# Graph layer with two edge types: message sums, ReLU, residual, normalisation

A Trainium2 kernel in Tile, and a series of changes to it. Each change is traced through the code, then its result is given.

The kernel multiplies the node features by the weights on TensorE, keeps the products as three bf16 pieces in `m3`, and also writes them to `table` in DRAM. The first `NW` windows of `WN` = 160 nodes sum their messages by matmuls with one-hot matrices (`ranks`, `sums`), and the remaining nodes go in blocks of 128 through `gathered`, which fetches rows of `table` by indirect DMA. `close` adds the pieces, applies ReLU, adds the residual and normalises. `Plan.add` records for each operation which buffer keys it reads and writes, and `plan.run` orders the operations by these dependencies and by their due times. `counts` collects how many edges each group matched; a matmul with `ones` adds them up, and if the total differs from `E`, `sums_over_all` computes everything again.

## The inputs

The reference program's inputs, by name, type and shape:

~~~text
x: float32 [6250, 128]
src: int32 [100000]
dst: int32 [100000]
edge_type_2: int32 [100000]
L0_gnn_W_data: float32 [128, 128]
L0_gnn_b_data: float32 [128]
L0_gnn_W_control: float32 [128, 128]
L0_gnn_b_control: float32 [128]
L0_gnn_W_self: float32 [128, 128]
L0_gnn_b_self: float32 [128]
~~~

## The kernel

This version passes the check below. Parts that the changes do not touch are left out, as marked.

~~~python
from contextlib import ExitStack
from math import prod
import concourse.bass as bass
import concourse.tile as tile
from concourse import mybir
from concourse.bass import ds
from concourse.masks import make_identity
from concourse._compat import with_exitstack
F32 = mybir.dt.float32
BF16 = mybir.dt.bfloat16
I32 = mybir.dt.int32
AF = mybir.ActivationFunctionType
ALU = mybir.AluOpType
AX = mybir.AxisListType
SP = mybir.EngineType.SP
ACT = mybir.EngineType.Activation
PSUM = bass.MemoryType.PSUM
DRAM = bass.MemoryType.DRAM
P = 128
D = 128
D3 = 3 * D
N = 6250
E = 100000
NB = 49
NP = NB * P
EPS = 1e-05
BAD = 1e6
WN = 160
KT = 21
WIN = KT * P
GROUPS = [1, 2] + [4] * 6 + [2]
NW = sum(GROUPS)
R = 32
W4 = WN - P
NT = 2 * NB
NS = 25
LIST = 64
EL = 6
BASE = 128.0
NGB = -(-(N - NW * WN) // P)
GT = [-(-(min(P, N - NW * WN - P * i) * 17) // P) + 1 for i in range(NGB)]
GB = 4
NBD = -(-(NW + NGB) // 16) * 16
RH = 4
RL = E // (125 * RH)
class Buf:
    def __init__(self, plan, pool, shape, dtype, name, bufs=1, room=None):
        self.pool, self.shape, self.dtype, self.name, self.bufs, self.room = (
            pool, shape, dtype, name, bufs, room)
        plan.rings.setdefault(name, []).append(self)
        self.users, self.keys, self.tile = [], {}, None
    @property
    def t(self):
        if self.tile is None:
            if self.room is None:
                self.tile = self.pool.tile(self.shape, self.dtype, name=self.name, bufs=self.bufs)
            else:
                p, *dims = self.shape
                t = self.pool.tile([p, self.room], self.dtype, name=self.name, bufs=self.bufs)
                names = "abcd"[: len(dims)]
                sizes = dict(zip(names, dims))
                self.tile = t[:, : prod(dims)].rearrange(
                    f"p ({' '.join(names)}) -> p {' '.join(names)}", **sizes)
        return self.tile
class Op:
    __slots__ = ("alts", "due", "lat", "deps", "after", "left", "ready", "start", "end", "out",
                 "index", "engine")
    def __init__(self, alts, due, lat):
        self.alts, self.due, self.lat = alts, due, lat
        self.deps, self.after, self.out = [], [], []
class Plan:
    HOP = {"PE": 0.22, "ACT": 0.15, "DVE": 0.11, "POOL": 0.12, "SP": 0.12}
    OTHER = 0.5
    def __init__(self):
        self.ops, self.rings = [], {}
    def add(self, engine, dur, fn, due, r=(), w=(), lat=0.0):
        alts = engine if isinstance(engine, list) else [(engine, dur, fn)]
        op = Op(alts, due, lat)
        op.index = len(self.ops)
        self.ops.append(op)
        deps = set()
        for items, writes in ((r, False), (w, True)):
            for item in items:
                b, key = item if isinstance(item, tuple) else (item, None)
                for k, (ws, rs) in b.keys.items():
                    if key is None or k is None or k == key:
                        deps.update(ws)
                        if writes:
                            deps.update(rs)
                if writes and key is None:
                    b.keys = {}
                ws, rs = b.keys.setdefault(key, ([], []))
                if writes:
                    b.keys[key] = ([op], [])
                else:
                    rs.append(op)
                if not b.users or b.users[-1] is not op:
                    b.users.append(op)
        deps.discard(op)
        op.deps = list(deps)
        return op
    def since(self, op, engine):
        return op.ready + (0.0 if op.alts[0][0] == engine else self.OTHER)
    def run(self):
# ... lines 105 to 124 left out
        def offer(op):
            for e, _, _ in op.alts:
                lists.setdefault(e, []).append(op)
                free.setdefault(e, 0.0)
# ... lines 129 to 133 left out
        while len(order) < n:
            best = None
            for e, cand in lists.items():
                if not cand:
                    continue
                t0 = max(free[e], min(self.since(op, e) for op in cand))
                if best is not None and t0 > best[0]:
                    continue
# ... lines 142 to 154 left out
            for o in op.out:
                if op in o.deps:
                    same = op.lat == 0 and all(a == e for a, _, _ in o.alts)
                    o.ready = max(o.ready, op.end + (0.0 if same else op.lat + self.HOP[e]))
                    o.left -= 1
                if op in o.after:
                    o.ready = max(o.ready, op.start)
                    o.left -= 1
                if not o.left:
# ... lines 164 to 182 left out
def split(n, parts):
    return [n // parts + (i < n % parts) for i in range(parts)]
@with_exitstack
def kernel_body(ctx, tc, x, xt, edges, w, bias, out):
    nc = tc.nc
    const = ctx.enter_context(tc.tile_pool(name="const", bufs=1))
    total = const.tile([1, 1], I32, name="total")
    with ExitStack() as main:
        sums_over_windows(main, tc, x, xt, edges, w, bias, out, total)
    matched = nc.values_load(total[0:1, 0:1])
    with tc.If(matched != E), ExitStack() as rest:
        sums_over_all(rest, tc, x, xt, edges, w, bias, out)
def dve(cols, rate=1.04):
    return 0.07 + cols * rate / 1000
def act(cols):
    return 0.055 + cols / 1200
def sums_over_windows(ctx, tc, x, xt, edges, w, bias, out, total):
    nc = tc.nc
    V, A, G, T, S = nc.vector, nc.scalar, nc.gpsimd, nc.tensor, nc.sync
    dram = ctx.enter_context(tc.tile_pool(name="dram", bufs=1, space=DRAM))
    const = ctx.enter_context(tc.tile_pool(name="consts", bufs=1))
    work = ctx.enter_context(tc.tile_pool(name="work", bufs=2))
    ps = ctx.enter_context(tc.tile_pool(name="ps", bufs=1, space=PSUM))
    ctx.enter_context(tc.manual_schedule())
    plan = Plan()
    add = plan.add
    table = dram.tile([NT * P, D3], BF16, name="table")
    packed = dram.tile([len(GROUPS), 2, P, NT], BF16, name="packed")
    def B(pool, shape, dtype, name, bufs=1, room=None):
        return Buf(plan, pool, shape, dtype, name, bufs, room)
    def C(shape, dtype, name):
        return Buf(plan, const, shape, dtype, name, 1)
    T0 = 36.0
    TW = 13.0
    LAT = 0.1
    r0 = C([125, RH, 1], I32, "r0")
    add("SP", 0.1, lambda: S.dma_start(
        r0.t, edges.rearrange("(p h k) c -> p h (k c)", p=125, h=RH)[:, :, 1:2]), -10.0, w=[r0],
        lat=4.0)
    w_sb = C([D, D3], F32, "w_sb")
    b1 = C([1, D3], F32, "b1")
    add("ACT", 0.1, lambda: A.dma_start(w_sb.t, w), 0.0, [], [w_sb], lat=2.5)
    add("ACT", 0.1, lambda: A.dma_start(b1.t, bias), 0.0, [], [b1], lat=2.5)
    iota_f = C([P, P], F32, "iota_f")
    add("POOL", 0.4, lambda: G.iota(iota_f.t, pattern=[[1, P]], base=0, channel_multiplier=0,
                                    allow_small_or_imprecise_dtypes=True), 0.0, w=[iota_f])
    pid = C([P, 1], F32, "pid")
    add("POOL", 0.2, lambda: G.iota(pid.t, pattern=[[0, 1]], base=0, channel_multiplier=1,
                                    allow_small_or_imprecise_dtypes=True), 0.0, w=[pid])
    def vec(due, cols, fn, r, w, rate=1.04):
        return add("DVE", dve(cols, rate), fn, due, r, w)
    bound_f = C([P, NBD], F32, "bound_f")
    vec(0.1, NW, lambda: V.tensor_scalar_mul(bound_f.t[:, :NW], iota_f.t[:, :NW], float(WN)),
        [iota_f], [(bound_f, 0)])
    vec(0.1, NBD - NW, lambda: V.tensor_scalar(bound_f.t[:, NW:], iota_f.t[:, : NBD - NW], float(P),
                                          float(NW * WN), op0=ALU.mult, op1=ALU.add),
        [iota_f], [(bound_f, 1)])
    ones = C([P, 1], F32, "ones")
    vec(0.1, 1, lambda: V.memset(ones.t, 1.0), [], [ones])
    ident = C([P, P], F32, "ident")
    vec(0.2, P, lambda: V.tensor_scalar(ident.t, iota_f.t[:, :P], pid.t, None, op0=ALU.is_equal),
        [iota_f, pid], [ident])
    bound_p = C([NBD, 1], F32, "bound_p")
# ... lines 246 to 253 left out
    vec(6, LIST, lambda: V.tensor_copy(iota_b.t, iota_f.t[:, :LIST]), [iota_f], [iota_b])
    iota1_b = C([P, WN], BF16, "iota1_b")
    vec(3, P, lambda: V.tensor_scalar_add(iota1_b.t[:, :P], iota_f.t, 1.0), [iota_f],
        [(iota1_b, 0)])
# ... lines 258 to 262 left out
    vec(4, P, lambda: V.tensor_scalar(ltri_f.t, iota_f.t[:, :P], pid.t, None, op0=ALU.is_gt),
        [iota_f, pid], [ltri_f])
    ltri = C([P, P], BF16, "ltri")
    vec(6, P, lambda: V.tensor_copy(ltri.t, ltri_f.t), [ltri_f], [ltri])
    tri = C([P, P], BF16, "tri")
    tri_f = C([P, P], F32, "tri_f")
    vec(4, P, lambda: V.scalar_tensor_tensor(tri_f.t, ident.t, BASE, ltri_f.t, op0=ALU.mult,
                                             op1=ALU.add), [ident, ltri_f], [tri_f])
    vec(4, P, lambda: V.tensor_copy(tri.t, tri_f.t), [tri_f], [tri])
    rest = C([P, P], BF16, "rest")
    vec(4, P, lambda: V.tensor_scalar(rest.t, tri_f.t, -1.0, 1.0, op0=ALU.mult, op1=ALU.add),
        [tri_f], [rest])
    fold = C([3 * R, R], F32, "fold")
    vec(30, R, lambda: V.tensor_add(fold.t, ident.t[: 3 * R, 0:R], ident.t[: 3 * R, R : 2 * R]),
        [ident], [fold])
    vec(30, R, lambda: V.tensor_add(fold.t, fold.t, ident.t[: 3 * R, 2 * R : 3 * R]),
        [ident, fold], [fold])
    minus = C([P, P], BF16, "minus")
    vec(1.5, P, lambda: V.tensor_scalar_mul(minus.t, ident.t, -1.0), [ident], [minus])
    wbase = C([P, NW], I32, "wbase")
    add("POOL", 0.2, lambda: G.iota(wbase.t, pattern=[[WN, NW]], base=-1, channel_multiplier=0),
        0.3, w=[wbase])
    one3 = C([P, P], BF16, "one3")
    vec(0.3, P, lambda: V.memset(one3.t, 0.0), [], [one3], 0.3)
    for i in range(3):
        vec(0.3, P, lambda i=i: V.memset(one3.t[R * i : R * i + 1, :], 1.0), [], [one3], 0.3)
    counts = C([P, len(GROUPS) + NGB], F32, "counts")
    vec(2, 1, lambda: V.memset(counts.t, 0.0), [], [counts])
    low = lambda: B(ps, [P, 512], F32, "vt", 1)
    begun = C([125, RH, NBD], F32, "begun")
    r0f = C([125, RH], F32, "r0f")
    vec(0.3, 1, lambda: V.tensor_copy(r0f.t, r0.t[:, :, 0]), [r0], [r0f])
    sh0 = [125, RH, NBD]
    vec(0.3, RH * NBD, lambda: V.tensor_tensor(
        begun.t, bound_f.t[:125, None, :].to_broadcast(sh0), r0f.t[:, :, None].to_broadcast(sh0),
        op=ALU.is_gt), [r0f, bound_f], [begun])
    row_ps = low()
    def count_rows():
        for h in range(RH):
            T.matmul(row_ps.t[:NBD, 0:1], begun.t[:, h, :], ones.t[:125], start=h == 0,
                     stop=h == RH - 1)
    add("PE", 0.3, count_rows, 0.4, [begun, ones], [row_ps])
    row_f = C([NBD, 1], F32, "row_f")
    vec(0.5, 1, lambda: V.tensor_scalar(row_f.t, row_ps.t[:NBD, 0:1], -1.0, 0.0, op0=ALU.add,
                                        op1=ALU.max), [row_ps], [row_f])
    row_i = C([NBD, 1], I32, "row_i")
    vec(0.5, 1, lambda: V.tensor_copy(row_i.t, row_f.t), [row_f], [row_i])
    er = C([NBD, RL, 3], I32, "er")
    add("POOL", 1.0, lambda: G.indirect_dma_start(
        out=er.t.rearrange("p k c -> p (k c)"), out_offset=None,
        in_=edges.rearrange("(p k) c -> p (k c)", k=RL),
        in_offset=bass.IndirectOffsetOnAxis(ap=row_i.t[:, 0:1], axis=0)),
        0.5, [row_i], [er], lat=3.5)
    dst_f = C([NBD, RL], F32, "dst_f")
    less = C([NBD, RL], BF16, "less")
# ... lines 318 to 329 left out
    first = C([1, NBD], I32, "first")
    tops = [(0, NW, E - WIN)] + [(NW + i, NW + i + 1, E - nt * P) for i, nt in enumerate(GT)]
    for a, b, top in tops:
        vec(0.9, b - a, lambda a=a, b=b, top=top: V.tensor_scalar_min(
            first.t[:, a:b], first_ps.t[:1, a:b], float(top)), [first_ps], [(first, a)])
    def load_edges(b, n, out_, due, buf, key, engine):
        def fn():
            eng, typ = (S, SP) if engine == "SP" else (A, ACT)
            if b:
                at = nc.values_load(
                    first.t[0:1, b : b + 1], engines=(typ,), min_val=0, max_val=E - n,
                    skip_runtime_bounds_check_because="it counts edges and is held to E - n")
                src = edges[ds(at, n), :]
            else:
                src = edges[:n, :]
            eng.dma_start(out_(), src.rearrange("(p k) c -> p k c", k=n // P))
        add(engine, 1.0 if b else 0.1, fn, due, [first] if b else [], [(buf, key)], lat=2.0)
    left = C([1, D3], F32, "left")
    mid = C([1, D3], BF16, "mid")
# ... lines 349 to 355 left out
    add("ACT", 0.4, lambda: A.copy(brows.t[R : R + 1], mid.t), 0.6, [mid], [(brows, 1)])
    evict = lambda o, src, cols, due, r, w, lat=0.0: add(
        [("ACT", act(cols), lambda: A.copy(o(), src())),
         ("DVE", dve(cols), lambda: V.tensor_copy(o(), src()))], None, None, due, r, w, lat)
    copy = lambda o, src, cols, due, r, w: add(
        [("ACT", 0.1 + cols / 1000, lambda: A.copy(o(), src())),
# ... lines 362 to 368 left out
    CH = 4
    XC = 4 * WN
    MS = 1.3
    DQ = 10
    chunks = {}
    m3_key = lambda g: [(m3, (min(g, NS - 1), i)) for i in range(3)]
    for q in range(NS):
# ... lines 376 to 379 left out
        if c not in chunks:
            n = min(CH, NB - c * CH) * P
            chunks[c] = xa = B(work, [D, n], F32, "xc", 3, XC)
            e = ("ACT", A) if c == 1 else ("SP", S)
            add(e[0], 0.1, lambda xa=xa, c=c, n=n, e=e: e[1].dma_start(
                xa.t, xt[:, c * CH * P : c * CH * P + n]), due - 5, [], [xa], lat=3.0)
        xa = chunks[c]
        mp = B(ps, [P, 512], F32, *(("a", 2) if q % 5 > 2 else ("g", 3)))
        for i, b in enumerate(bs):
            def product(i=i, b=b, c=c, xa=xa, mp=mp, q=q):
                o = mp.t[:, 256 * i : 256 * i + 256]
                at = (b - c * CH) * P
                T.matmul(o, xa.t[:, at : at + P], w_sb.t[:, : 2 * D], start=i == 0, stop=False,
                         skip_group_check=True)
                T.matmul(o, one3.t, brows.t[:, : 2 * D], start=False, stop=q < DQ,
                         skip_group_check=True)
# ... lines 396 to 414 left out
                def less_(mp=mp, ts=ts, i=i, nb=nb):
                    for h in range(nb):
                        T.matmul(mp.t[:, 256 * h : 256 * h + 256], minus.t,
                                 m3.t[:, ts.start + 2 * h : ts.start + 2 * h + 2,
                                      i * D : (i + 1) * D],
                                 start=False, stop=i == 1, skip_group_check=True)
                add("PE", 0.11 * nb, less_, d + 0.6, [minus, (m3, (q, i))], [mp])
        if q % 2 or q == NS - 1:
            t0 = 4 * (q - q % 2)
            add("SP", 0.1, lambda t0=t0, t1=ts.stop: S.dma_start(
                tv[:, t0:t1, :], m3.t[:, t0:t1, :]), due + 8, m3_key(q) + m3_key(q - q % 2),
                [(table_b, q)], lat=4.5)
    def own(o, lhs, n):
        qs = [(j, min(R, n - R * j)) for j in range(-(-n // R))]
        for j, m in qs:
            T.matmul(o(j, m), lhs(j, m), w_sb.t[:, 2 * D :], start=False, stop=False,
                     skip_group_check=True)
        for j, m in qs:
            T.matmul(o(j, m), one3.t[:, :m], brows.t[:, 2 * D :], start=False, stop=False,
                     skip_group_check=True)
    def close(tag, n0, step, rows, sums_a, block, due):
        nw = len(sums_a)
        nb = nw + bool(block)
        m0 = rows
        xr = B(work, [P, nb, D], F32, "xr" + tag, 2, (5 if tag == "" else 1) * D)
        h = xr
        pick = lambda ap: ap[n0 : n0 + nw * step, :].rearrange("(b p) f -> p b f", p=step)[:m0]
        late = m3_key(6)
        add("SP", 0.1, lambda: S.dma_start(xr.t[:m0, :nw, :], pick(x)), due - 20, late,
            [(xr, ("x", k)) for k in range(nw)], lat=2.5)
        mb = R * len(block)
        if block:
            xb = B(work, [D, len(block), W4], F32, "xb", 2, 4 * W4)
            b0, b1_ = block[0][0] - P, block[-1][0] + R
            for j, (at, _) in enumerate(block):
                add("SP", 0.1, lambda at=at, j=j: S.dma_start(
                    xr.t[R * j : R * j + R, nw, :], x[at : at + R, :]), due - 20, late,
                    [(xr, ("x", nw + j))], lat=2.5)
            add("SP", 0.1, lambda: S.dma_start(
                xb.t, xt[:, b0:b1_].rearrange("d (b p) -> d b p", p=WN)[:, :, P:]), due - 20, late,
                [xb], lat=2.5)
            f = low()
            def mms():
                o = lambda j, m: f.t[R * j : R * j + R, :D]
                for j, (_, bs) in enumerate(block):
                    T.matmul(o(j, R), fold.t, bs.t, start=True, stop=False, skip_group_check=True)
                own(o, lambda j, m: xb.t[:, j, :], mb)
            add("PE", 0.6, mms, due, [xb, w_sb, one3, brows, fold] + [b for _, b in block], [f])
        mv = B(work, [P, nb, 2], F32, "mv" + tag, 2, 10)
        for k in range(nb):
            if k < nw:
                a, da = sums_a[k]
                m = m0
                s = B(work, [P, D], F32, "s", 3)
                vec(da, D3 + 70, lambda a=a, s=s, m=m: V.tensor_reduce(
                    s.t[:m], a.t[:m, :D3].rearrange("p (c d) -> p d c", c=3), axis=AX.X,
                    op=ALU.add), [a], [s])
                keys = [("x", k)]
                got, src = s, lambda s=s, m=m: s.t[:m]
            else:
                da, m = due + 1, mb
                keys = [("x", nw + j) for j in range(len(block))]
                got, src = f, lambda f=f, m=m: f.t[:m, :D]
            vec(da, D + 70, lambda src=src, k=k, m=m: V.scalar_tensor_tensor(
                h.t[:m, k, :], src(), 0.0, xr.t[:m, k, :], op0=ALU.max, op1=ALU.add),
                [got] + [(xr, key) for key in keys], [(h, ("a", k))] + [(h, key) for key in keys])
            st = B(work, [P, 6], F32, "st", 4)
            add("DVE", 0.28, lambda k=k, st=st, m=m: V.bn_stats(st.t[:m], h.t[:m, k, :]), da + 1,
# ... lines 483 to 487 left out
        due2 = due + 2
        parts = [(slice(0, nb), m0)] if not block or mb == m0 else [
            (slice(0, nw), m0), (slice(nw, nb), mb)]
        for c, m in parts:
# ... lines 492 to 509 left out
        for k in range(nb):
# ... lines 511 to 517 left out
            add([("ACT", 0.39, fa), ("DVE", 0.26, fv)], None, None, due2 + 1,
                [nm, mv, rstd, (h, ("a", k))], [(h, ("n", k))])
        add("SP", 0.1, lambda: S.dma_start(pick(out), h.t[:m0, :nw, :]), due2 + 2,
            [(h, ("n", k)) for k in range(nw)], [], lat=2.0)
        for j, (at, _) in enumerate(block):
            add("SP", 0.1, lambda at=at, j=j: S.dma_start(
                out[at : at + R, :], h.t[R * j : R * j + R, nw, :]), due2 + 2,
                [(h, ("n", nw))], [], lat=2.0)
    def ranks(gi, w0, nw, when, step, engines):
        nh = (nw + 1) // 2
# ... lines 528 to 537 left out
        F = lambda name, dt=F32: B(work, [P, KT, nw], dt, name, 1, rm)
# ... lines 539 to 542 left out
        vec(when, n, lambda: V.tensor_sub(wr(rel), win.t[:, :, :, 1],
                                          wbase.t[:, w0 : w0 + nw, None].to_broadcast(sh)),
            [win, wbase], [rel])
        vec(when, n, lambda: V.tensor_single_scalar(lows.t, rel.t, WN + 0.5, op=ALU.is_lt),
            [rel], [lows])
        vec(when, n, lambda: V.scalar_tensor_tensor(
            inside.t, rel.t, 0.5, lows.t, op0=ALU.is_ge, op1=ALU.mult,
            accum_out=counts.t[:, gi : gi + 1]), [rel, lows], [inside, (counts, gi)])
        vec(when, n, lambda: V.tensor_single_scalar(wr(cb), win.t[:, :, :, 0], 7,
                                                    op=ALU.arith_shift_right), [win], [cb])
# ... lines 553 to 576 left out
        for ci in range(4):
            hot, k0, k1 = hots[ci], ks[ci], ks[ci + 1]
            for k in range(k0, k1):
                due = when + 2 + step * k
                vec(due - (2.0 if k else 0.5), nw * NT, lambda k=k, hot=hot, k0=k0: V.tensor_tensor(
                    hot.t[:, k - k0].rearrange("p w (c d) -> p w c d", d=2),
# ... lines 583 to 586 left out
                def mm(wt, k, start, stop, hot=hot, k0=k0):
                    m = hot.t[:, k - k0].rearrange("p w c -> p (w c)")
                    for j in range(4):
                        T.matmul(acc.t[R * j : R * j + R, : nw * NT], wt.t[:, R * j : R * j + R],
                                 m, start=start, stop=stop, skip_group_check=True)
                add("PE", nw * NT / 2400, lambda k=k, mm=mm: mm(tri, k, k == 0, k == KT - 1), due,
                    [(hot, k), tri], [acc])
                vec(due, nw * NT, lambda k=k: V.tensor_reduce(
                    slot.t[:, k, :], acc.t[:, : nw * NT].rearrange("p (w c) -> p w c", c=NT),
                    axis=AX.X, op=ALU.max), [acc], [(slot, k)]).lat = 2 * LAT
                if k < KT - 1:
                    add("PE", nw * NT / 2400, lambda k=k, mm=mm: mm(rest, k, False, False), due,
                        [(hot, k), rest], [acc])
            dc = when + 3 + step * k1
            m = (k1 - k0) * nw
            c = slice(k0 * nw, k1 * nw)
# ... lines 603 to 618 left out
            def scatter(k0=k0, k1=k1, two=two, hot=hot):
                for k in range(k0, k1):
                    for i in range(nw):
                        q = 64 * (i % 2)
                        T.matmul(vv()[q : q + 64, i // 2, :],
                                 two.t[:, (k - k0) * nw + i].rearrange("p f r -> p (f r)"),
                                 hot.t[:, k - k0, i, :], start=k == 0 and i < 2, stop=k == KT - 1,
                                 skip_group_check=True)
# ... lines 627 to 631 left out
        def take():
            if both:
                A.copy(vs.t[:, :both], vv()[:, :both])
            if both < nh:
                A.copy(vs.t[:64, both], vv()[:64, both])
        add("ACT", act(nh * NT), take, d2 + 1, [vt], [vs])
        def put():
            if both:
                S.dma_start(packed[gi, :both].rearrange("h p c -> p h c"), vs.t[:, :both])
            if both < nh:
                S.dma_start(packed[gi, both, :64], vs.t[:64, both])
# ... lines 643 to 669 left out
        def prefix():
            for j in range(4):
                T.matmul(sp_ps.t[R * j : R * j + R, 0:nw], ltri.t[:, R * j : R * j + R], n8b.t,
                         start=True, stop=True, skip_group_check=True)
# ... lines 674 to 697 left out
        def listed():
            for i in range(nw):
                q = 64 * (i % 2)
                o = 8 + 4 * (i // 2)
                for e in range(EL):
                    T.matmul(sp_ps.t[q : q + 64, o : o + 3], hl.t[:, i * EL + e, :],
                             f4.t[:, i, e, :], start=e == 0, stop=e == EL - 1,
                             skip_group_check=True)
# ... lines 706 to 755 left out
    def sums(gi, w0, nw, placed):
# ... lines 757 to 761 left out
        for i in range(nw):
            due = T0 + (w0 + i) * TW
            sp = B(work, [P, R, NT], BF16, "rows", 3)
            add("SP", 0.1, lambda i=i, sp=sp: S.dma_start(
                sp.t.rearrange("p r c -> p (r c)"),
                packed[gi, i // 2, (i % 2) * 64 : (i % 2) * 64 + R, :]
                .rearrange("r c -> (r c)")[None, :].to_broadcast([P, R * NT])),
                due - 12, [(packed_b, gi)], [sp], lat=3.0)
            half = R // 2
            for q in range(2):
                rs = slice(q * half, (q + 1) * half)
                add("DVE", dve(half * NT, 0.26), lambda sp=sp, rs=rs: V.tensor_scalar(
                    sp.t[:, rs], sp.t[:, rs], pid1.t, None, op0=ALU.is_equal), due - 4 + q,
                    [sp, pid1], [sp])
            hot2 = B(work, [P, NS, WN], BF16, "hot2", 2)
            for c0 in range(0, NS, 5):
                s4 = [P, 5, WN // 2, 2]
                vec(due - 1.5 + TW * c0 / NS, 5 * WN, lambda i=i, hot2=hot2, s4=s4, c0=c0:
                    V.tensor_tensor(
                        hot2.t[:, c0 : c0 + 5].rearrange("p g (c d) -> p g c d", d=2),
# ... lines 782 to 785 left out
            for g in range(NS):
                d = due + TW * g / NS
                gp = B(ps, [P, 512], F32, "g", 3)
                last = g == NS - 1
                def stage1(g=g, gp=gp, sp=sp, last=last):
                    for t in range(2 if last else 4):
                        T.matmul(gp.t[R * t : R * t + R, :D3], sp.t[:, :, 4 * g + t],
                                 m3.t[:, 4 * g + t, :], start=True, stop=True)
                add("PE", 0.165, stage1, d, [sp] + m3_key(g), [gp])
                if last:
                    gs = gls[i]
                    evict(lambda gs=gs: gs.t[:64], lambda gp=gp: gp.t[:64, :D3], D3, d + 0.3,
                          [gp], [(gs, "t")], LAT)
                else:
                    gs = B(work, [P, D3], BF16, "gs", 6)
                    evict(lambda gs=gs: gs.t, lambda gp=gp: gp.t[:, :D3], D3, d + 0.3, [gp], [gs],
                          LAT)
                def stage2(g=g, gs=gs, a=a, hot2=hot2, last=last):
                    for j in range(4):
                        T.matmul(a.t[R * j : R * j + R, :D3], hot2.t[:, g, R * j : R * j + R],
                                 gs.t, start=g == 0, stop=False, skip_group_check=True)
                    for c in range(3):
                        T.matmul(a.t[R * c : R * c + R, D3:], hot2.t[:, g, P:],
                                 gs.t[:, c * D : (c + 1) * D], start=False, stop=last,
                                 skip_group_check=True)
                add("PE", 0.22, stage2, d + 0.9, [gs, (hot2, g // 5)], [a])
                if g == 12:
                    def own_a(i=i, a=a, xc=xc):
                        own(lambda j, m: a.t[R * j : R * j + R, :D],
                            lambda j, m: xc.t[:, i * WN + R * j : i * WN + R * j + R], P)
                    add("PE", 0.3, own_a, d + 1, [xc, w_sb, one3, brows], [a])
            bs = B(work, [3 * R, D], F32, "bs", 5)
            evict(lambda bs=bs: bs.t, lambda a=a: a.t[: 3 * R, D3:], D, due + TW + 0.8, [a], [bs])
            got.append((w0 + i, a, due + TW + 0.8, bs))
        return got
    gbase = C([P, NGB], I32, "gbase")
    add("POOL", 0.2, lambda: G.iota(gbase.t, pattern=[[P, NGB]], base=NW * WN - 1,
                                    channel_multiplier=0), 3, w=[gbase])
    def gathered(bis, when, step):
        nt, k_ = GT[bis[0]], len(bis)
        n = nt * k_
        gi = len(GROUPS) + bis[0]
        top = GB * max(GT)
        raw = B(work, [P, k_, nt, 3], I32, "t_raw", 2, 3 * top)
        for j, bi in enumerate(bis):
            load_edges(NW + bi, nt * P, lambda j=j: raw.t[:, j], when - 14 + 0.1 * j, raw, j, "SP")
        G2 = lambda name, dt=F32: B(work, [P, k_, nt], dt, "t_" + name, 1, top)
        rel, lows, ins, far = (G2(k) for k in ("rel", "lows", "ins", "far"))
        cb, idx = G2("cb", I32), B(work, [P, n], I32, "t_idx", 2, top)
        code = B(work, [P, n, 2], BF16, "t_code", 2, 2 * top)
        d = when - 8
        nn = min(P, N - NW * WN - P * bis[0])
        fl = lambda b: b.t.rearrange("p b k -> p (b k)")
        f2 = lambda b: fl(b)[:, :, None].to_broadcast([P, n, 2])
# ... lines 840 to 844 left out
        vec(d, n, lambda: V.scalar_tensor_tensor(
            ins.t, rel.t, 0.5, lows.t, op0=ALU.is_ge, op1=ALU.mult,
            accum_out=counts.t[:, gi : gi + 1]), [rel, lows], [ins, (counts, gi)])
        vec(d, n, lambda: V.tensor_single_scalar(cb.t, raw.t[:, :, :, 0], 7,
                                                 op=ALU.arith_shift_right), [raw], [cb])
# ... lines 850 to 857 left out
        KB = 6
        for j, bi in enumerate(bis):
            n0 = NW * WN + bi * P
            xc = B(work, [D, P], F32, "t_xc", 2)
            start = when + step * nt * j
            add("SP", 0.1, lambda xc=xc, n0=n0: S.dma_start(xc.t[:, :nn], xt[:, n0 : n0 + nn]),
                start, m3_key(6), [xc], lat=2.5)
            ga = B(ps, [P, 512], F32, "ga", 1)
            for k in range(nt):
                at = start + step * k
                kk = j * nt + k
                if k % KB == 0:
                    kn = min(KB, nt - k)
                    hot = B(work, [P, kn, P], BF16, "t_hot", 2, KB * P)
                    s4 = [P, kn, P // 2, 2]
                    vec(at + 1, kn * P, lambda hot=hot, kk=kk, kn=kn, s4=s4: V.tensor_tensor(
                        hot.t.rearrange("p k (c d) -> p k c d", d=2),
                        iota1_b.t[:, :P].rearrange("p (c d) -> p c d", d=2)[:, None]
# ... lines 876 to 878 left out
                add("POOL", 1.25, lambda m=m, kk=kk: G.indirect_dma_start(
                    out=m.t, out_offset=None, in_=table[:, :],
                    in_offset=bass.IndirectOffsetOnAxis(ap=idx.t[:, kk : kk + 1], axis=0)),
                    at, [idx, table_b], [m], lat=2.0)
                def mm(m=m, hot=hot, k=k, ga=ga):
                    for i in range(-(-nn // R)):
                        T.matmul(ga.t[R * i : R * i + R, :D3], hot.t[:, k % KB, R * i : R * i + R],
                                 m.t, start=k == 0, stop=False, skip_group_check=True)
                add("PE", 0.165, mm, at + 4.5, [hot, m], [ga])
            end = start + step * nt + 6
            add("PE", 0.3, lambda ga=ga, xc=xc: own(
                lambda i, m: ga.t[R * i : R * i + m, :D],
                lambda i, m: xc.t[:, R * i : R * i + m], nn), end, [xc, w_sb, one3, brows], [ga])
            close("g", n0, nn, nn, [(ga, end)], [], end + 2)
    w0 = 0
    todo = []
    for gi, nw in enumerate(GROUPS):
        if gi == 0:
            when, step, engines = 3.0, 0.9, ["SP"]
        elif gi == 1:
            when, step, engines = 18.0, 1.1, ["SP", "ACT"]
        else:
            when, step, engines = T0 + w0 * TW - 58, 1.8, ["SP"]
            if gi == 2:
                when, step = 36.0, 1.3
        todo.append((gi, w0, nw, when, step, engines))
        w0 += nw
    placed = [ranks(*a) for a in todo]
    held = []
    for gi, w0, nw, *_ in todo:
        got = sums(gi, w0, nw, placed[gi])
        held += [(i * WN + P, bs) for i, _, _, bs in got]
        block, held = (held, []) if gi else ([], held)
        close("", w0 * WN, WN, P, [(a, d) for _, a, d, _ in got], block,
              T0 + (w0 + nw) * TW + 2)
    g0, g1 = T0 + 2 * TW, T0 + (NW - 2) * TW
    step = max((g1 - g0) / max(sum(GT), 20), 1.3)
    done = 0
    full = len(GT) - (GT[-1] != GT[0])
    for b0 in range(0, NGB, GB):
        for bis in (range(b0, min(b0 + GB, full)), range(max(b0, full), min(b0 + GB, NGB))):
            if len(bis):
                gathered(list(bis), g0 + step * done, step)
                done += sum(GT[bi] for bi in bis)
    total_ps = low()
    nt = len(GROUPS) + NGB
    add("PE", 0.1, lambda: T.matmul(total_ps.t[:1, :nt], ones.t, counts.t, start=True, stop=True),
        1e4, [ones, counts], [total_ps])
    total_f = C([1, 1], F32, "total_f")
    vec(1e4, nt, lambda: V.tensor_reduce(total_f.t, total_ps.t[:1, :nt], axis=AX.X, op=ALU.add),
        [total_ps], [total_f])
    vec(1e4, 1, lambda: V.tensor_copy(total, total_f.t), [total_f], [])
    plan.run()
def sums_over_all(ctx, tc, x, xt, edges, w, bias, out):
    nc = tc.nc
    dram = ctx.enter_context(tc.tile_pool(name="dram_all", bufs=1, space=DRAM))
    const = ctx.enter_context(tc.tile_pool(name="const_all", bufs=1))
    work = ctx.enter_context(tc.tile_pool(name="work_all", bufs=2))
    ps = ctx.enter_context(tc.tile_pool(name="ps_all", bufs=1, space=PSUM))
    EC = 125
    rows = dram.tile([2 * NP, D], F32, name="rows_all")
    own = dram.tile([NP, D], F32, name="own_all")
    sums = dram.tile([N + P, D], F32, name="sums")
    w_sb = const.tile([D, D3], F32, name="w_all")
    nc.sync.dma_start(w_sb, w)
    b_sb = const.tile([1, D3], F32, name="b_all")
    nc.sync.dma_start(b_sb, bias)
    one = const.tile([1, P], F32, name="one_all")
    nc.vector.memset(one, 1.0)
    for b in range(NB):
        xs = work.tile([D, P], F32, name="xs_all")
        nc.sync.dma_start(xs, xt[:, b * P : (b + 1) * P])
        y = ps.tile([P, D3], F32, name="y_all")
        nc.tensor.matmul(y, xs, w_sb, start=True, stop=False)
        nc.tensor.matmul(y, one, b_sb, start=False, stop=True)
        ys = work.tile([P, D3], F32, name="ys_all")
# ... lines 955 to 959 left out
    ident = const.tile([P, P], F32, name="ident_all")
    make_identity(nc, ident)
    earlier = const.tile([P, P], F32, name="earlier")
# ... lines 963 to 965 left out
    spare = const.tile([P, 1], F32, name="spare")
    nc.gpsimd.iota(spare, pattern=[[0, 1]], base=N, channel_multiplier=1,
                   allow_small_or_imprecise_dtypes=True)
    zero = const.tile([P, D], F32, name="zero")
# ... lines 970 to 973 left out
    with tc.For_i(0, E, EC) as i:
        e = work.tile([EC, 3], I32, name="e")
        nc.sync.dma_start(e, edges[ds(i, EC), :])
        far = work.tile([EC, 1], I32, name="far_all")
        nc.vector.tensor_scalar(far, e[:, 2:3], 0.0, float(NP), op0=ALU.not_equal, op1=ALU.mult)
        idx1 = work.tile([EC, 1], I32, name="idx1")
        nc.vector.tensor_add(idx1, far, e[:, 0:1])
        m = work.tile([EC, D], F32, name="m")
# ... lines 982 to 985 left out
        to = work.tile([EC, 1], F32, name="to")
        nc.vector.tensor_copy(to, e[:, 1:2])
        to_ps = ps.tile([EC, EC], F32, name="to_ps")
        nc.tensor.transpose(to_ps, to.to_broadcast([EC, EC]), ident[:EC, :EC])
        same = work.tile([EC, EC], F32, name="same")
        nc.vector.tensor_single_scalar(same, to_ps, to, op=ALU.is_equal)
        again = work.tile([EC, EC], F32, name="again")
        n_again = work.tile([EC, 1], F32, name="n_again")
        nc.vector.scalar_tensor_tensor(again, same, 1.0, earlier[:EC, :EC], op0=ALU.mult,
                                       op1=ALU.mult, accum_out=n_again)
        away = work.tile([EC, 1], F32, name="away")
        nc.vector.tensor_sub(away, spare[:EC], to)
        nc.vector.scalar_tensor_tensor(away, n_again, 0.0, away, op0=ALU.is_gt, op1=ALU.mult)
        dest = work.tile([EC, 1], I32, name="dest")
        nc.vector.tensor_add(dest, away, to)
        sum_ps = ps.tile([EC, D], F32, name="sum_ps")
        nc.tensor.matmul(sum_ps, same, m, start=True, stop=True)
        sm = work.tile([EC, D], F32, name="sm")
# ... lines 1004 to 1008 left out
    for b in range(NB):
# ... lines 1010 to 1012 left out
        for name, src in (("s_in", sums), ("o_in", own), ("x_in", x)):
            t = work.tile([P, D], F32, name=name)
            nc.sync.dma_start(t[:n], src[bs, :])
            parts.append(t)
        h = work.tile([P, D], F32, name="h_all")
        nc.vector.tensor_add(h[:n], parts[0][:n], parts[1][:n])
        nc.vector.scalar_tensor_tensor(h[:n], h[:n], 0.0, parts[2][:n], op0=ALU.max, op1=ALU.add)
        st = work.tile([P, 6], F32, name="st_all")
        nc.vector.bn_stats(st[:n], h[:n])
        mv = work.tile([P, 2], F32, name="mv_all")
        nc.vector.bn_aggr(mv[:n], st[:n])
        v = work.tile([P, 4], F32, name="v_all")
# ... lines 1025 to 1034 left out
def kernel(x, src, dst, edge_type_2, L0_gnn_W_data, L0_gnn_b_data, L0_gnn_W_control,
# ... lines 1036 to 1052 left out
    args = [
        nc.dram_tensor(name, a.shape, mybir.dt.from_np(a.dtype), kind="ExternalInput").ap()
        for name, a in arrays.items()
    ]
    args.append(nc.dram_tensor("out_0", (N, D), F32, kind="ExternalOutput").ap())
# ... lines 1058 to 1062 left out
~~~

## The check

Each version is built for the chip and then run in the instruction-level simulator with its race detector on. The run must end, and the outputs must be finite and agree with the reference within bounds. A version can fail by a data race (a PSUM bank conflict among them), a semaphore race, a deadlock, NaN or inf, wrong values, a read of memory that it has not written, or a refusal by the build. The simulator fills memory that was never written with NaN and refuses most reads of bytes that still belong to an earlier tile. Tile gives a tile its slot at its first write; tiles of one tag take their slots in the order in which the code first writes them, while other ready work may be reordered; a deadlock over slots is found when the kernel is built.

## Change 1, to the kernel above

~~~diff
--- before.py
+++ after.py
@@ -28,7 +28,7 @@
 WN = 160
 KT = 21
 WIN = KT * P
-GROUPS = [1, 2] + [4] * 6 + [2]
+GROUPS = [1, 2] + [4] * 7
 NW = sum(GROUPS)
 R = 32
 W4 = WN - P
@@ -287,7 +287,6 @@
     for i in range(3):
         vec(0.3, P, lambda i=i: V.memset(one3.t[R * i : R * i + 1, :], 1.0), [], [one3], 0.3)
     counts = C([P, len(GROUPS) + NGB], F32, "counts")
-    vec(2, 1, lambda: V.memset(counts.t, 0.0), [], [counts])
     low = lambda: B(ps, [P, 512], F32, "vt", 1)
     begun = C([125, RH, NBD], F32, "begun")
     r0f = C([125, RH], F32, "r0f")
~~~

The change turns the last window group from two windows into four, which makes `NW` 31 and leaves fewer nodes to `gathered`, and it removes the memset of `counts`. Two things are to be checked: whether every column of `counts` that the `total_ps` matmul reads is written by some other instruction, and whether the buffers and slices sized from `GROUPS`, `NW` and `NGB` stay consistent in `ranks`, `sums` and `close`.

With `NW` = 31 there are 6250 - 4960 = 1290 nodes left, so `NGB` is 11 and `counts` has 9 + 11 = 20 columns. The nine calls of `ranks` write columns 0 to 8 through `accum_out`. `gathered` sets `gi = len(GROUPS) + bis[0]`, so one call fills a single column for up to `GB` = 4 blocks. `full` is 10, the calls receive blocks 0-3, 4-7, 8-9 and 10, and the columns they write are 9, 13, 17 and 19.

The matmul `T.matmul(total_ps.t[:1, :nt], ones.t, counts.t, start=True, stop=True)` reads all 20 columns. Columns 10, 11, 12, 14, 15, 16 and 18 had only the memset, which is removed, so the matmul reads seven columns that were never written. On a chip their leftover bytes would enter `total` and decide the `tc.If` branch.

The sizes do hold: `NBD` stays 48 for 31 + 11 entries, and a group of four needs `nb` = 5, which is the room of `xr`.

Verdict: it reads memory that it has not written, or goes out of bounds.

Result: the version read memory that it had not written, or went out of bounds.

~~~text
RuntimeError: Attempt to read data for sbuf tensor counts_131 (id: 34) accessed memory that's partially uninitialized
~~~

## Change 2, to the kernel above

~~~diff
--- before.py
+++ after.py
@@ -28,7 +28,7 @@
 WN = 160
 KT = 21
 WIN = KT * P
-GROUPS = [1, 2] + [4] * 6 + [2]
+GROUPS = [1, 2] + [4] * 8
 NW = sum(GROUPS)
 R = 32
 W4 = WN - P
~~~

The change replaces the window groups after the first two with eight groups of four, so `NW` becomes 35 and `gathered` handles six blocks, the last of ten nodes. Two things are to be checked: whether `first`, `bound_f` and `packed` cover the new counts of windows, blocks and groups, and whether `gathered`, `own` and `close` treat the ten-node block without touching unwritten rows.

`NW` is 35 and 6250 - 5600 = 650 nodes remain, so `NGB` is 6 and `NBD` is 41 rounded up to 48. `bound_f` gets 35 window bounds from `iota_f` and 13 block bounds, which fills its 48 columns. `tops` covers columns 0 to 40 of `first`, and `gathered` passes `load_edges` nothing above `NW + 5` = 40. `packed` has ten groups for `gi` 0 to 9. All three cover the new counts.

The last block starts at 5600 + 640 = 6240 with `nn` = 10. `xc` receives columns `:nn`, and `own` with n = 10 makes one piece with m = 10, so it reads only those ten. The loop in `mm` runs once per call and writes rows 0 to 31 of `ga`; `close` reduces `a.t[:m]` with m = 10. `pick` stops at 6250 = `N`. No unwritten row is read.

`counts` has 16 columns. `gathered` writes 10, 14 and 15, and the memset leaves zero in 11 to 13, so the total is sound.

Verdict: it passes the check.

Result: the version passed the check.

## Change 3, on top of change 2

~~~diff
--- before.py
+++ after.py
@@ -28,7 +28,7 @@
 WN = 160
 KT = 21
 WIN = KT * P
-GROUPS = [1, 2] + [4] * 8
+GROUPS = [1, 2] + [4] * 6
 NW = sum(GROUPS)
 R = 32
 W4 = WN - P
@@ -287,7 +287,6 @@
     for i in range(3):
         vec(0.3, P, lambda i=i: V.memset(one3.t[R * i : R * i + 1, :], 1.0), [], [one3], 0.3)
     counts = C([P, len(GROUPS) + NGB], F32, "counts")
-    vec(2, 1, lambda: V.memset(counts.t, 0.0), [], [counts])
     low = lambda: B(ps, [P, 512], F32, "vt", 1)
     begun = C([125, RH, NBD], F32, "begun")
     r0f = C([125, RH], F32, "r0f")
~~~

The change cuts the groups of four from eight to six, so that `NW` is 27 and `NGB` is 16, and it drops the memset that filled `counts`. Two things are to be checked: whether `NBD`, `bound_f` and `first` hold all windows and blocks of the new division, and whether the `accum_out` writes in `ranks` and `gathered` together fill every `counts` column that the `total_ps` matmul reads.

`NW` is 27 and 6250 - 4320 = 1930 nodes remain, so `NGB` is 16 and `NBD` is 43 rounded up to 48. `bound_f` takes 27 window bounds and 21 block bounds. `tops` fills columns 0 to 42 of `first`, and the last block reads column 27 + 15 = 42. This division fits.

`counts` has 8 + 16 = 24 columns. The eight calls of `ranks` write columns 0 to 7. In `gathered` the column is `len(GROUPS) + bis[0]`, one for a whole list of blocks. With `full` = 15 the lists are 0-3, 4-7, 8-11, 12-14 and 15, which gives columns 8, 12, 16, 20 and 23. That makes 13 of 24.

The other eleven, such as 9, 10 and 11, held zeros only through the deleted memset. The `total_ps` matmul takes `counts.t` whole and so reads eleven columns that were never written. On a chip, leftover bytes would enter `total`, which chooses the `tc.If` branch.

Verdict: it reads memory that it has not written, or goes out of bounds.

Result: the version read memory that it had not written, or went out of bounds.

~~~text
RuntimeError: Attempt to read data for sbuf tensor counts_131 (id: 34) accessed memory that's partially uninitialized
~~~

## Change 4, to the kernel above

~~~diff
--- before.py
+++ after.py
@@ -445,14 +445,12 @@
         mb = R * len(block)
         if block:
             xb = B(work, [D, len(block), W4], F32, "xb", 2, 4 * W4)
-            b0, b1_ = block[0][0] - P, block[-1][0] + R
             for j, (at, _) in enumerate(block):
                 add("SP", 0.1, lambda at=at, j=j: S.dma_start(
                     xr.t[R * j : R * j + R, nw, :], x[at : at + R, :]), due - 20, late,
                     [(xr, ("x", nw + j))], lat=2.5)
-            add("SP", 0.1, lambda: S.dma_start(
-                xb.t, xt[:, b0:b1_].rearrange("d (b p) -> d b p", p=WN)[:, :, P:]), due - 20, late,
-                [xb], lat=2.5)
+                add("SP", 0.1, lambda at=at, j=j: S.dma_start(
+                    xb.t[:, j, :], xt[:, at : at + R]), due - 20, late, [(xb, j)], lat=2.5)
             f = low()
             def mms():
                 o = lambda j, m: f.t[R * j : R * j + R, :D]
~~~

The change loads `xb` with one DMA per window of `block`, each under its own key `(xb, j)`, in place of one strided DMA over the whole range. Two things are to be checked: whether `mms`, which lists `xb` without a key, waits for every one of these DMAs, and whether `xt[:, at : at + R]` puts in `xb.t[:, j, :]` the same columns as the strided view.

`mms` lists `xb` without a key. In `add` the test `if key is None or k is None or k == key` is then true for every key in `b.keys`, so the writers under all `(xb, j)` go into its `deps`. A block holds 3 windows after the second group, then 4 in each of six groups, and 2 at the end; that many DMAs are waited for. `own` runs over `mb` = 32 * `len(block)` and reads exactly `xb.t[:, j, :]` for those j. No slice is missed.

The entries of `block` are consecutive windows with `at` = i * 160 + 128. The strided view began at `block[0][0] - P`, cut the range into pieces of 160 and kept columns 128 to 159 of each, which are columns `at` to `at + 31`. For windows 0 to 2 these begin at 128, 288 and 448 in both forms. `R` and `W4` are both 32, so each slice is filled completely.

The slices are disjoint, and `lambda at=at, j=j` binds each pair at its own iteration, so no DMA overwrites another's columns.

Verdict: it passes the check.

Result: the version passed the check.

## Change 5, on top of change 2

~~~diff
--- before.py
+++ after.py
@@ -214,7 +214,7 @@
         return Buf(plan, const, shape, dtype, name, 1)
     T0 = 36.0
     TW = 13.0
-    LAT = 0.1
+    LAT = 0.15
     r0 = C([125, RH, 1], I32, "r0")
     add("SP", 0.1, lambda: S.dma_start(
         r0.t, edges.rearrange("(p h k) c -> p h (k c)", p=125, h=RH)[:, :, 1:2]), -10.0, w=[r0],
@@ -287,7 +287,6 @@
     for i in range(3):
         vec(0.3, P, lambda i=i: V.memset(one3.t[R * i : R * i + 1, :], 1.0), [], [one3], 0.3)
     counts = C([P, len(GROUPS) + NGB], F32, "counts")
-    vec(2, 1, lambda: V.memset(counts.t, 0.0), [], [counts])
     low = lambda: B(ps, [P, 512], F32, "vt", 1)
     begun = C([125, RH, NBD], F32, "begun")
     r0f = C([125, RH], F32, "r0f")
~~~

The change raises the planning latency `LAT` from 0.1 to 0.15 and removes the memset of `counts`, with the groups left at eight of four. Two things are to be checked: whether the order that `plan.run` derives from the new `LAT` keeps all dependencies and slot reuse valid, and whether each `counts` column read by the `total_ps` matmul receives a value from an `accum_out` write.

In the printed lines, `LAT` is the `lat` of the evictions of `gp` in `sums`, and twice `LAT` that of the reduction into `slot`. The printed lines of `run` use `lat` in `same` and in `o.ready = max(o.ready, op.end + (0.0 if same else op.lat + self.HOP[e]))`. The lists `op.deps` are built in `add` from buffers and keys, and `o.left -= 1` counts them down whatever `lat` is. At 0.1 and at 0.15 `same` is false for these operations. The larger value moves estimated start times and removes no dependency.

`counts` has 10 + 6 = 16 columns here. The ten calls of `ranks` write columns 0 to 9. `gathered` writes column `len(GROUPS) + bis[0]` once per list; with `full` = 5 the lists are 0-3, 4 and 5, so the columns are 10, 14 and 15.

Columns 11, 12 and 13 had only the memset, and it is deleted. The `total_ps` matmul reads `counts.t` whole, so in any order it reads three columns that were never written. On a chip their leftover bytes would enter `total` and decide the `tc.If` branch.

Verdict: it reads memory that it has not written, or goes out of bounds.

Result: the version read memory that it had not written, or went out of bounds.

~~~text
RuntimeError: Attempt to read data for sbuf tensor counts_131 (id: 34) accessed memory that's partially uninitialized
~~~
